# Reworked edge-routing, first-LayerNorm and FFN-weight-load schedule in the graph-attention layer

A Trainium2 kernel in raw Bass, reviewed for correctness before it was run.

## The reference

~~~python
import numpy as np
import jax
import jax.numpy as jnp
def _softmax(x, axis=-1):
    return jax.nn.softmax(x, axis=axis)
def _gelu(x):
    return jax.nn.gelu(x, approximate=True)
def _silu(x):
    return jax.nn.silu(x)
def _sigmoid(x):
    return jax.nn.sigmoid(x)
def _layernorm(x, axis=-1, eps=1e-05):
    m = jnp.mean(x, axis=axis, keepdims=True)
    v = jnp.var(x, axis=axis, keepdims=True)
    return (x - m) / jnp.sqrt(v + eps)
def _scatter_add(tgt, idx, src, axis=0):
    return tgt.at[idx].add(src)
def _segment_sum(src, seg, n):
    return jax.ops.segment_sum(src, seg, n)
kernel_name = 'mk_gps_d1_gnn_r32_6d92fe'
def setup_inputs(seed: int=0):
    np.random.seed(seed)
    _w = jnp.asarray
    def _rec_inputs():
        import jax
        import jax.numpy as jnp
        _gk = jax.random.key(seed)
        x = -0.0003019 + 1 * jax.random.normal(jax.random.fold_in(_gk, 1), (625, 1024), jnp.float32)
        src = jax.random.randint(jax.random.fold_in(_gk, 2), (10000,), 0, 625, jnp.int32)
        dst = jax.random.randint(jax.random.fold_in(_gk, 3), (10000,), 0, 625, jnp.int32)
        _o = jnp.argsort(dst, stable=True)
        src = src[_o]
        dst = dst[_o]
        return (x, src, dst)
    x, src, dst = _rec_inputs()
    def _L0_gnn_setup():
        import jax, jax.numpy as jnp
        import numpy as np
        N, IN_FEAT, OUT_FEAT, HEADS, E = (625, 1024, 256, 4, 10000)
        NEG_SLOPE = 0.2
        key = jax.random.key(seed)
        k1, k2, k3, k4, k5, k6 = jax.random.split(key, 6)
        h = jax.random.normal(k1, (N, IN_FEAT), dtype=jnp.float32)
        src = jax.random.randint(k2, (E,), 0, N, dtype=jnp.int32)
        dst = jax.random.randint(k3, (E,), 0, N, dtype=jnp.int32)
        W = jax.random.normal(k4, (HEADS, IN_FEAT, OUT_FEAT), dtype=jnp.float32) * (1.0 / np.sqrt(IN_FEAT))
        a_l = jax.random.normal(k5, (HEADS, OUT_FEAT), dtype=jnp.float32) * (1.0 / np.sqrt(OUT_FEAT))
        a_r = jax.random.normal(k6, (HEADS, OUT_FEAT), dtype=jnp.float32) * (1.0 / np.sqrt(OUT_FEAT))
        return {'h': h, 'W': W, 'a_l': a_l, 'a_r': a_r, 'src': src, 'dst': dst}
    _L0_gnn_all = _L0_gnn_setup()
    _L0_gnn_in = {k: v for k, v in _L0_gnn_all.items() if k in ('W', 'a_l', 'a_r')}
    del _L0_gnn_all
    def _L0_mix_setup():
        import jax, jax.numpy as jnp
        import numpy as np
        B, S, D_MODEL, N_HEADS = (4, 256, 1024, 16)
        D_K = D_MODEL // N_HEADS
        key = jax.random.key(seed)
        k1, k2, k3 = jax.random.split(key, 3)
        x = jax.random.normal(k1, (B, S, D_MODEL), dtype=jnp.float32)
        w_qkv = jax.random.normal(k2, (D_MODEL, 3 * D_MODEL), dtype=jnp.float32) * (1.0 / np.sqrt(D_MODEL))
        w_o = jax.random.normal(k3, (D_MODEL, D_MODEL), dtype=jnp.float32) * (1.0 / np.sqrt(D_MODEL))
        return {'x': x, 'w_qkv': w_qkv, 'w_o': w_o}
    _L0_mix_all = _L0_mix_setup()
    _L0_mix_in = {k: v for k, v in _L0_mix_all.items() if k in ('w_qkv', 'w_o')}
    del _L0_mix_all
    def _L0_ffn_setup():
        import jax, jax.numpy as jnp
        import numpy as np
        IN_FEATURES = 1024
        OUT_FEATURES = 1024
        B, S = (8, 128)
        key = jax.random.key(seed)
        kx, kw = jax.random.split(key)
        x = jax.random.normal(kx, (B, S, IN_FEATURES), dtype=jnp.float32)
        weight = jax.random.normal(kw, (OUT_FEATURES, IN_FEATURES), dtype=jnp.float32) * 0.1
        bias = jnp.zeros((OUT_FEATURES,), dtype=jnp.float32)
        return {'x': x, 'weight': weight, 'bias': bias}
    _L0_ffn_all = _L0_ffn_setup()
    _L0_ffn_in = {k: v for k, v in _L0_ffn_all.items() if k in ('weight', 'bias')}
    del _L0_ffn_all
    return {'x': x, 'src': src, 'dst': dst, 'L0_gnn_W': _L0_gnn_in['W'], 'L0_gnn_a_l': _L0_gnn_in['a_l'], 'L0_gnn_a_r': _L0_gnn_in['a_r'], 'L0_mix_w_qkv': _L0_mix_in['w_qkv'], 'L0_mix_w_o': _L0_mix_in['w_o'], 'L0_ffn_weight': _L0_ffn_in['weight'], 'L0_ffn_bias': _L0_ffn_in['bias']}
def reference(x, src, dst, L0_gnn_W, L0_gnn_a_l, L0_gnn_a_r, L0_mix_w_qkv, L0_mix_w_o, L0_ffn_weight, L0_ffn_bias):
    import jax
    import jax.numpy as jnp
    def _L0_gnn_ref(h, W, a_l, a_r, src, dst):
        import jax, jax.numpy as jnp
        import numpy as np
        N, IN_FEAT, OUT_FEAT, HEADS, E = (625, 1024, 256, 4, 10000)
        NEG_SLOPE = 0.2
        z = jnp.einsum('ni,hif->nhf', h, W)
        el = jnp.einsum('nhf,hf->nh', z, a_l)
        er = jnp.einsum('nhf,hf->nh', z, a_r)
        e = jax.nn.leaky_relu(el[src] + er[dst], NEG_SLOPE)
        m = jax.ops.segment_max(e, dst, num_segments=N)
        ex = jnp.exp(e - m[dst])
        s = jax.ops.segment_sum(ex, dst, num_segments=N)
        alpha = ex / s[dst]
        out = jax.ops.segment_sum(alpha[:, :, None] * z[src], dst, num_segments=N)
        return out.reshape(N, HEADS * OUT_FEAT)
    def _L0_mix_ref(x, w_qkv, w_o):
        import jax, jax.numpy as jnp
        import numpy as np
        B, S, D_MODEL, N_HEADS = (4, 256, 1024, 16)
        D_K = D_MODEL // N_HEADS
        b, s, dm = x.shape
        h, d = (N_HEADS, D_K)
        qkv = (x @ w_qkv).reshape(b, s, 3, h, d)
        q, k, v = (qkv[:, :, 0], qkv[:, :, 1], qkv[:, :, 2])
        q = jax.nn.elu(q) + 1.0
        k = jax.nn.elu(k) + 1.0
        kv = jnp.einsum('bnhd,bnhf->bhdf', k, v)
        k_sum = k.sum(axis=1)
        numerator = jnp.einsum('bnhd,bhdf->bnhf', q, kv)
        denominator = jnp.einsum('bnhd,bhd->bnh', q, k_sum)[..., None] + 1e-06
        attn = (numerator / denominator).reshape(b, s, dm)
        return attn @ w_o
    def _L0_ffn_ref(x, weight, bias):
        import jax, jax.numpy as jnp
        import numpy as np
        IN_FEATURES = 1024
        OUT_FEATURES = 1024
        B, S = (8, 128)
        w_scale = jnp.mean(jnp.abs(weight))
        q_weight = jnp.sign(weight) * (jnp.abs(weight) > 0.5 * w_scale).astype(weight.dtype)
        i_scale = jnp.max(jnp.abs(x)) / 127.0
        q_input = jnp.clip(jnp.round(x / i_scale), -128.0, 127.0)
        out = jnp.einsum('bsk,ok->bso', q_input, q_weight) * w_scale * i_scale
        out = out + bias
        return out
    xn = _layernorm(x, axis=-1)
    x = x + _L0_gnn_ref(xn, L0_gnn_W, L0_gnn_a_l, L0_gnn_a_r, src, dst) + _L0_mix_ref(xn[None], L0_mix_w_qkv, L0_mix_w_o)[0]
    x = x + _L0_ffn_ref(_layernorm(x, axis=-1)[None], L0_ffn_weight, L0_ffn_bias)[0]
    return x
_drawn_inputs = setup_inputs
def setup_inputs(seed=0):
    import zlib
    import numpy as np
    out = dict(_drawn_inputs(seed))
    spreads = {'L0_ffn_bias': (0.0, 0.1)}
    factors = {}
    for name, (base, spread) in spreads.items():
        noise = np.random.default_rng([zlib.crc32(name.encode()), seed]).standard_normal(out[name].shape)
        drawn = base * np.exp(spread * noise) if base else spread * noise
        out[name] = jnp.asarray(drawn.astype(out[name].dtype))
    for name, factor in factors.items():
        out[name] = (out[name] * factor).astype(out[name].dtype)
    return out
~~~

## The kernel before

This version passed the check below.

Parts that the change does not touch are left out, as marked.

~~~python
import concourse.bass as bass
from concourse import mybir
from contextlib import ExitStack
def gps_layer(nc, x, edges, a_lr, weights, ffn_weights, bias, out):
    f32, f32r, bf16 = mybir.dt.float32, mybir.dt.float32r, mybir.dt.bfloat16
    f16, i16, i32, fp8 = mybir.dt.float16, mybir.dt.int16, mybir.dt.int32, mybir.dt.float8e4
    ALU, ACT = mybir.AluOpType, mybir.ActivationFunctionType
    AX = mybir.AxisListType
    ds = bass.ds
    N, D = x.shape
    P = 125
    NT = N // P
    KT = D // 128
    HEADS, F = 4, 256
    CH = 512
    DK, PAIR = 64, 128
    NPAIR = D // PAIR
    HP = NPAIR // 2
    E = edges.shape[1]
    ET = E // P
    QUAD = 4
    assert NT * P == N and ET * P == E
    SPART = (N + 2) // 3
    NB = NT * 3
    UT = 2
    USLOTS = UT * 128
    UNITS = (E + NB * (USLOTS - 1)) // USLOTS
    TILES = UNITS * UT
    ULOAD = 4
    UPAD = (UNITS + ULOAD - 1) // ULOAD * ULOAD
    BATCH = 8
    NROUTE = ET // BATCH
    NOH = (TILES + BATCH - 1) // BATCH
    RSLOTS = 4
    OHSLOTS = 7
    CODE0 = 1024
    assert CODE0 + P * SPART < 0x7C00 and 2 * SPART <= 512 and NT == 5 and ET % BATCH == 0
    MAGIC = 12582912.0
    NEG = -1.0e38
    NEG_FLOOR = -4.0e37
    SLOPE, LN_EPS, DEN_EPS = 0.2, 1e-5, 1e-6
    Z_CH, KV_CH = 2, 4
    N1 = N // 2 // 2 * 2
    HALVES = [(slice(0, N1), slice(0, N1)), (slice(N1 - N % 2, N), slice(N1, N))]
    ELS = 4
    RQ = (Z_CH + KV_CH) * KT
    UPS = 2 * NT
    NU = D // CH * KT
    ctx = ExitStack()
    with ctx:
        base = (nc.sbuf_base + 31) // 32 * 32
        AREA = 60480
        RAW, WHI, WLO = 126016, 134208, 142400
        KVO, CNT, MSK, ELB, GAT = 150592, 154752, 161024, 167296, 172320
        PHI, TERN, TMP, FRAW, IOTA, END = 174752, 184992, 193184, 203424, 207520, 208800
        ctx.enter_context(nc.sbuf_tensor("arena", [128, END], mybir.dt.uint8))
        def at(name, shape, dtype, offset):
            return nc.alloc_sbuf_tensor_at(name, shape, dtype, offset=base + offset)
        def sb(name, shape, dtype=f32):
            return ctx.enter_context(nc.sbuf_tensor(name, shape, dtype))
# ... lines 61 to 76 left out
        row_tot = at("row_tot", [P, NB], f16, AREA + 18752)
        bucket = at("bucket", [P, 8, NB], f32, AREA + 18784)
        below = at("below", [P, P], f16, AREA + 19264)
        ones_h = at("ones_h", [P, P], f16, AREA + 19520)
        unit_b = at("unit_b", [P, UPAD, NB], f32, AREA + 19776)
        unit_t = at("unit_t", [P, 4, UPAD], f32, AREA + 23136)
        route_p = at("route_p", [P, RSLOTS, 2, 128, 4], f16, AREA + 24064)
        route_c = at("route_c", [P, RSLOTS, 2, TILES, 4], f16, AREA + 32256)
        alr = at("alr", [P, 2, D], f32, TERN)
        HOME = AREA + 61568
        count_iota = at("count_iota", [128, SPART, 4], f16, HOME)
        unit_col = at("unit_col", [P, UPAD], i32, HOME + 1696)
        slot_v = at("slot_v", [128, TILES], f16, HOME + 1920)
        slot_f = at("slot_f", [128, 2, TILES], f32, HOME + 2144)
        slot_d = at("slot_d", [128, TILES], f16, HOME + 3008)
        slot_s = at("slot_s", [128, TILES], f16, HOME + 3232)
        OH_AT = [AREA + 40960 + 5376 * i for i in range(3)] + [CNT + 5376 * i for i in range(3)] + [GAT + 4224]
        onehot_d = [at(f"onehot_d{i}", [128, 2, P, 4], f16, o) for i, o in enumerate(OH_AT)]
        onehot_s = [at(f"onehot_s{i}", [128, 2, SPART, 4], f16, o + 2016) for i, o in enumerate(OH_AT)]
        wo_hi = at("wo_hi", [128, KT, D], f32r, AREA)
        wo_lo = at("wo_lo", [128, KT, D], f32r, AREA + 32768)
        w_raw = at("w_raw", [128, QUAD, CH], f32, RAW)
        w_hi = at("w_hi", [128, QUAD, CH], f32r, WHI)
        w_lo = at("w_lo", [128, QUAD, CH], f32r, WLO)
        tern = at("tern", [128, KT, D], fp8, TERN)
# ... lines 102 to 138 left out
        ps = ctx.enter_context(nc.psum_tensor("ps", [128, 8, 512], f32))
        pt_ps = ps[:, 5:8, :].rearrange("p b (c q) -> p (b c) q", q=128)
        AGG = 7
        def sem(name):
            return ctx.enter_context(nc.semaphore(name))
# ... lines 144 to 187 left out
        LNB = 10
        PARTS = [(0, CH), (CH, D)]
        LAST_PARTS = [(0, CH), (CH, CH + CH // 2), (CH + CH // 2, D)]
        NUNIT = HEADS * NT
        UNIT_STEPS = [5, 6, 7, 9, 10, 11, 12, 13, 14, 15]
        PHI_UNIT = UNIT_STEPS.index(KT + 1)
        EL_STEP = 1
# ... lines 195 to 202 left out
        NSTREAM = RQ + 2 * NU
        EARLY = RQ + QUAD
        PB = [3, 3, 2]
# ... lines 206 to 213 left out
        def _(sp):
            CUTS = [(0, P // 16 * 16), (P // 16 * 16, P)]
# ... lines 216 to 218 left out
            for t in range(NT):
                for lo, hi in CUTS:
                    sp.dma_start(x_sb[lo:hi, t, :], x[t * P + lo:t * P + hi, :]).then_inc(x_in[t], 16)
            for s in range(QUAD):
                sp.dma_start(w_raw[:, s, :], weights[s]).then_inc(raw_in[s], 16)
            def load_quad(q):
                for s in range(QUAD):
                    sp.wait_ge(w_ready, q * QUAD + (s + 1 - QUAD))
                    sp.dma_start(w_raw[:, s, :], weights[ds(q * QUAD + s, 1)].rearrange("a p n -> p (a n)"))\
                      .then_inc(raw_in[s], 16)
            for s in range(2):
                sp.dma_start(f_raw[:, s, :], ffn_weights[s]).then_inc(f_in[s], 16)
            for lo, hi in CUTS:
                sp.dma_start(alr[lo:hi, :, :], bass.AP(a_lr.tensor, 0, [[0, hi - lo], [D, 2], [1, D]])).then_inc(alr_in, 16)
            QA = EARLY // QUAD + 1
            assert QA % 2 == 0 and NSTREAM % (2 * QUAD) == 0
            for k in range(KT - 1):
                sp.wait_ge(w_ready, k + 1)
                sp.dma_start(w_raw[:, k % QUAD, :], weights[QUAD + k]).then_inc(raw_in[k % QUAD], 16)
                for s in range(2):
                    sp.wait_ge(f_abs, 2 * k + s + 1)
                    sp.dma_start(f_raw[:, s, :], ffn_weights[2 * k + 2 + s]).then_inc(f_in[s], 16)
            sp.wait_ge(w_ready, KT)
            sp.dma_start(w_raw[:, QUAD - 1, :], weights[QUAD + KT - 1]).then_inc(raw_in[QUAD - 1], 16)
            with sp.Fori(KT // QUAD + 1, QA) as q:
                load_quad(q)
            for s in range(2):
                sp.wait_ge(el_ps, 2 * 2)
                sp.dma_start(f_raw[:, s, :], ffn_weights[s]).then_inc(f_in[s], 16)
            with sp.Fori(QA // 2, NSTREAM // QUAD // 2) as h:
                for s in range(2):
                    load_quad(h * 2 + s)
                    u = h * 2 + (s + 2 - QA)
                    sp.wait_ge(f_tern, u - 1)
                    sp.dma_start(f_raw[:, s, :], ffn_weights[ds(u, 1)].rearrange("a p n -> p (a n)"))\
                      .then_inc(f_in[s], 16)
            for u in range(2 + NSTREAM // QUAD - QA, NU):
                sp.wait_ge(f_tern, u - 1)
                sp.dma_start(f_raw[:, u % 2, :], ffn_weights[u]).then_inc(f_in[u % 2], 16)
            sp.wait_ge(q_done, 1)
            for lo, hi in CUTS:
                sp.dma_start(bias_sb[lo:hi, :], bass.AP(bias.tensor, 0, [[0, hi - lo], [1, D]])).then_inc(bias_in, 16)
            for t in range(NT):
                for i, (lo, hi) in enumerate(parts_of(t)):
                    sp.wait_ge(y_ready, 2 * t + i + 1)
                    for r0, r1 in CUTS:
                        sp.dma_start(out[t * P + r0:t * P + r1, lo:hi], x_sb[r0:r1, t, lo:hi]).then_inc(stored, 16)
            sp.wait_ge(stored, 2 * 16 * (2 * NT + 1))
        @block.gpsimd
        def _(pool):
            pool.memset(zeros[:], 0.0).then_inc(zeros_in, 1)
            pool.iota(bucket_iota[:], [[1, NB], [0, ET]], base=0, channel_multiplier=0,
                      allow_small_or_imprecise_dtypes=True).then_inc(consts, 1)
            pool.memset(ones[:], 1.0).then_inc(consts, 1)
            pool.memset(ones_h[:], 1.0).then_inc(consts, 1)
            pool.memset(ident[:], 0.0).then_inc(consts, 1)
            pool.wait_ge(consts, 4)
            pool.affine_select(out=below[:], in_=ones_h[:], compare_op=ALU.is_gt, fill=0.0, base=0,
                               pattern=[[1, P]], channel_multiplier=-1).then_inc(consts, 1)
            pool.affine_select(out=ident[:], in_=ident[:], compare_op=ALU.not_equal, fill=1.0, base=0,
                               pattern=[[-1, 128]], channel_multiplier=1).then_inc(consts, 1)
            pool.iota(count_iota[:], [[1, SPART], [0, 4]], base=0, channel_multiplier=0,
                      allow_small_or_imprecise_dtypes=True).then_inc(consts, 1)
            pool.memset(kv_blocks[:], 0.0).then_inc(kv_zero, 1)
            def lo_quad(q):
                for s in range(QUAD):
                    pool.wait_ge(w_hi_ready, q * QUAD + (s + 1))
                    pool.tensor_tensor(w_lo[:, s, :], w_raw[:, s, :], w_hi[:, s, :].bitcast(f32),
                                       ALU.subtract).then_inc(w_ready, 1)
            with pool.Fori(0, EARLY // QUAD) as q:
                lo_quad(q)
            def lo_q(i):
                pool.wait_ge(w_hi_ready, stream_q(i) + 1)
                pool.tensor_tensor(w_lo[:, i % QUAD, :], w_raw[:, stream_q(i) % QUAD, :],
                                   w_hi[:, i % QUAD, :].bitcast(f32), ALU.subtract).then_inc(w_ready, 1)
            def lo_o(i):
                c, k = i // KT, i % KT
                pool.wait_ge(w_hi_ready, stream_o(i) + 1)
                pool.tensor_tensor(wo_lo[:, k, c * CH:(c + 1) * CH], w_raw[:, stream_o(i) % QUAD, :],
                                   wo_hi[:, k, c * CH:(c + 1) * CH].bitcast(f32),
                                   ALU.subtract).then_inc(w_ready, 1)
            for i in range(NU):
                lo_o(i)
                if i + QUAD < NU:
                    lo_q(i + QUAD)
            pool.wait_ge(bias_in, 2 * 16)
            for t in range(NT):
                pool.wait_ge(centred_in, t + 1)
                pool.tensor_tensor(x_sb[:, t, :], x_sb[:, t, :], bias_sb[:], ALU.add).then_inc(biased, 1)
        @block.scalar
        def _(act):
            def hi_unit(slot):
                act.activation(w_hi[:, slot, :], w_raw[:, slot, :], ACT.Copy).then_inc(w_hi_ready, 1)
            def row(t):
                act.wait_ge(ln_s, 5 * t + 5)
                act.activation(ln[:, t, 1:2], ln[:, t, 0:1], ACT.Sqrt).then_inc(ln_std, 1)
                if t >= 2:
                    act.wait_ge(row_t, 2 * (t - 1))
                act.activation(rows[:, t % 2, :], x_sb[:, t, :], ACT.Identity, bias=ln[:, t, 7:8]).then_inc(row_mid, 1)
                act.wait_ge(row_mid, t + 1)
                act.wait_ge(ln_r, 4 * (t + 1))
                act.activation(rows[:, t % 2, :], rows[:, t % 2, :], ACT.Identity, scale=ln[:, t, 6:7])\
                   .then_inc(row_ready, 1)
            def split_rows(t):
                for b in range(2):
                    act.wait_ge(row_t, 2 * t + b + 1)
                    act.activation(act_hi[:, 4 * b:4 * b + 4, t * P:(t + 1) * P], row_ps(t, b),
                                   ACT.Copy).then_inc(act_hi_in, 1)
            def abs_of(u):
                act.wait_ge(f_in[u % 2], 16 * (u // 2 + 1))
                act.activation(f_raw[:, u % 2, :], f_raw[:, u % 2, :], ACT.Abs,
                               accum_out=abs_sum[:, u:u + 1]).then_inc(f_abs, 1)
            row(0)
            row(1)
            for t in range(NT):
                split_rows(t)
                if t == 0:
                    for s in range(QUAD):
                        act.wait_ge(raw_in[s], 16)
                        hi_unit(s)
                if t + 2 < NT:
                    row(t + 2)
            def step_split(ci, k, q):
                s = k % QUAD
                act.wait_ge(raw_in[s], q * 16 + 16)
                if k < KT - 1:
                    act.wait_ge(w_used, ci * (KT - 1) + (k + 1))
                else:
# ... lines 347 to 367 left out
            for nt in range(NT):
                act.activation(counts[:, nt, :2 * SPART], ps[:P, nt, :2 * SPART], ACT.Copy).then_inc(count_out, 1)
            for b in range(3):
                n = min(2, NT - 2 * b)
# ... lines 372 to 383 left out
            def exps_of(u, un):
                b = u % 2
                act.wait_ge(st, un * 6 + 6)
                act.wait_ge(pr, un * 2 + 1)
                act.activation(exp_a[:], score[:, b, :], ACT.Exp, bias=sm[:, u, 2:3]).then_inc(exps, 1)
                act.activation(exp_b[:], score[:, b, :], ACT.Exp, bias=sm[:, u, 3:4], scale=SLOPE).then_inc(exps, 1)
            with act.Fori(0, 2) as j:
                for g in range(2 * KT):
# ... lines 392 to 418 left out
            def hi_at(dst, pos):
                act.wait_ge(raw_in[pos % QUAD], 16 * (pos // QUAD + 1))
                act.activation(dst, w_raw[:, pos % QUAD, :], ACT.Copy).then_inc(w_hi_ready, 1)
            def hi_q(i):
                if i + QUAD < NU:
# ... lines 424 to 446 left out
            def second_ln(t):
                act.wait_ge(ln_b, LNB * t + 2)
                act.activation(ln[:, t, 1:2], ln[:, t, 0:1], ACT.Sqrt).then_inc(ln_std, 1)
                act.wait_ge(ln_b, LNB * t + 5)
                act.activation(centred[:, t, :], x_sb[:, t, :], ACT.Identity, bias=ln[:, t, 7:8]).then_inc(centred_in, 1)
            for t in range(NT):
                if t > 0:
# ... lines 454 to 458 left out
            def round_rows(t, h):
# ... lines 460 to 462 left out
                act.activation(quant_rows[:, t % 2, h * CH:(h + 1) * CH], rows[:, t % 2, h * CH:(h + 1) * CH],
                               ACT.Copy, bias=-MAGIC).then_inc(rounded, 1)
            def copy_quant_t(t, b):
                act.wait_ge(quant_ps, 2 * t + b + 1)
# ... lines 467 to 482 left out
        def _(dve):
            def rstd_step(i, c, signal, n, stride=1):
                if i > 0:
                    dve.wait_ge(signal, n + stride * (i - 1) + 1)
# ... lines 487 to 496 left out
            def buckets():
                dve.wait_ge(edges_in, 2 * 16)
                dve.tensor_scalar(edge_t[:, 0, :], e_dst, 1.0 / P, 0.5 / P - 0.5, ALU.mult, ALU.add).then_inc(edge, 1)
                dve.tensor_scalar(edge_t[:, 1, :], e_src, 1.0 / SPART, 0.5 / SPART - 0.5, ALU.mult, ALU.add).then_inc(edge, 1)
                dve.wait_ge(edge, 2)
                dve.tensor_scalar(edge_t[:, 2, :], edge_t[:, 0, :], MAGIC, MAGIC, ALU.add, ALU.subtract).then_inc(edge, 1)
# ... lines 503 to 512 left out
                dve.memset(upto[:, 0:1], 0.0).then_inc(edge, 1)
                dve.wait_ge(edge, 9)
                dve.wait_ge(consts, 7)
                dve.tensor_tensor(member.rearrange("p (b e) -> p b e", e=ET), bucket_iota[:],
                                  edge_c.rearrange("p (o e) -> p o e", o=1).broadcast_to([P, NB, ET]),
                                  ALU.is_equal).then_inc(edge, 1)
                dve.wait_ge(edge, 10)
                dve.tensor_tensor_scan(upto[:, 1:], member[:], member[:], 0.0, ALU.add, ALU.max).then_inc(edge, 1)
                dve.wait_ge(edge, 11)
                dve.tensor_tensor(row_tot[:], upto[:, ET::ET], upto[:, 0:NB * ET:ET], ALU.subtract).then_inc(masks, 1)
            def codes():
                dve.tensor_scalar(edge_t[:, 7, :], e_dst, float(SPART), float(CODE0), ALU.mult, ALU.add).then_inc(edge, 1)
                dve.wait_ge(edge, 12)
                dve.scalar_tensor_tensor(edge_t[:, 8, :], edge_t[:, 2, :], -float(P * SPART), edge_t[:, 7, :],
# ... lines 527 to 532 left out
            def places():
                before, total = ps[:P, 7, :NB], ps[:P, 7, NB:2 * NB]
                b = [bucket[:, i, :] for i in range(8)]
                dve.wait_ge(totals, 1)
                dve.tensor_scalar(b[0], total, 1.0 / USLOTS, 0.5 - 0.5 / USLOTS, ALU.mult, ALU.add).then_inc(ranked, 1)
                dve.wait_ge(ranked, 1)
                dve.tensor_scalar(b[1], b[0], MAGIC, MAGIC, ALU.add, ALU.subtract).then_inc(ranked, 1)
                dve.wait_ge(ranked, 2)
                dve.tensor_tensor_scan(b[2], b[1], b[1], 0.0, ALU.add, ALU.max).then_inc(ranked, 1)
                dve.tensor_tensor(b[3], before, upto[:, 0:NB * ET:ET], ALU.subtract).then_inc(ranked, 1)
                dve.wait_ge(ranked, 4)
                dve.tensor_tensor(b[4], b[2], b[1], ALU.subtract).then_inc(ranked, 1)
# ... lines 545 to 562 left out
                dve.scalar_tensor_tensor(edge_p[:], edge_c[:], -128.0, edge_t[:, 0, :], ALU.mult, ALU.add).then_inc(ranked, 1)
            def unit_columns():
                u = [unit_t[:, i, :] for i in range(4)]
                dve.tensor_tensor(unit_b[:], bucket[:, 2, :].rearrange("p (o b) -> p o b", o=1).broadcast_to([P, UPAD, NB]),
                                  count_iota[:P, :UPAD, 0:1].broadcast_to([P, UPAD, NB]), ALU.is_le).then_inc(ranked, 1)
                dve.wait_ge(ranked, 14)
                dve.reduce_sum(u[0], unit_b[:], axis=AX.X).then_inc(ranked, 1)
                dve.wait_ge(ranked, 15)
                dve.tensor_scalar(u[0], u[0], float(NB - 1), None, ALU.min).then_inc(ranked, 1)
                dve.wait_ge(ranked, 16)
                dve.tensor_scalar(u[1], u[0], 0.5, -0.25, ALU.mult, ALU.add).then_inc(ranked, 1)
                dve.tensor_scalar(u[2], u[0], float(SPART), None, ALU.mult).then_inc(ranked, 1)
                dve.wait_ge(ranked, 18)
                dve.tensor_scalar(u[3], u[1], MAGIC, MAGIC, ALU.add, ALU.subtract).then_inc(ranked, 1)
                dve.wait_ge(ranked, 19)
                dve.scalar_tensor_tensor(unit_col[:], u[3], float(512 - 2 * SPART), u[2], ALU.mult, ALU.add).then_inc(cols_ready, 1)
            def route_onehots(i):
                slot = i % RSLOTS
                if i >= RSLOTS:
                    dve.wait_ge(route_used, i - RSLOTS + 1)
                def of(t, n):
                    return t[:, BATCH * i:BATCH * (i + 1)].rearrange("p (g o t) -> p g o t", o=1, t=4).broadcast_to([P, 2, n, 4])
                def counted(n):
                    return count_iota[:P, :n, :].rearrange("p (o n) t -> p o n t", o=1).broadcast_to([P, 2, n, 4])
                dve.tensor_tensor(route_p[:, slot], counted(128), of(edge_p, 128), ALU.is_equal).then_inc(routes, 1)
                dve.tensor_tensor(route_c[:, slot], counted(TILES), of(edge_c, TILES), ALU.is_equal).then_inc(routes, 1)
                dve.wait_ge(routes, 3 * i + 2)
                dve.tensor_tensor(route_c[:, slot], route_c[:, slot], of(edge_v.bitcast(f16), TILES), ALU.mult).then_inc(routes, 1)
            def decode():
                dve.wait_ge(route_used, NROUTE)
                dve.tensor_copy(slot_v[:], ps[:, 7, :TILES]).then_inc(slots, 1)
                dve.wait_ge(slots, 1)
                dve.tensor_scalar(slot_f[:, 0, :], slot_v.bitcast(i16)[:], -float(CODE0), None, ALU.add).then_inc(slots, 1)
                dve.wait_ge(slots, 2)
                dve.tensor_scalar(slot_f[:, 1, :], slot_f[:, 0, :], 1.0 / SPART, 0.5 / SPART - 0.5, ALU.mult, ALU.add).then_inc(slots, 1)
                dve.wait_ge(slots, 3)
                dve.tensor_scalar(slot_d[:], slot_f[:, 1, :], MAGIC, MAGIC, ALU.add, ALU.subtract).then_inc(slots, 1)
                dve.wait_ge(slots, 4)
                dve.scalar_tensor_tensor(slot_s[:], slot_d[:], -float(SPART), slot_f[:, 0, :], ALU.mult, ALU.add).then_inc(slots, 1)
                dve.wait_ge(slots, 5)
            def count_onehots(i):
                slot, g = i % OHSLOTS, min(BATCH, TILES - BATCH * i) // 4
                if i >= OHSLOTS:
                    dve.wait_ge(oh_used, i - OHSLOTS + 1)
                def of(t, n):
                    return t[:, BATCH * i:BATCH * i + 4 * g].rearrange("p (g o t) -> p g o t", o=1, t=4).broadcast_to([128, g, n, 4])
                def counted(n):
                    return count_iota[:, :n, :].rearrange("p (o n) t -> p o n t", o=1).broadcast_to([128, g, n, 4])
                dve.tensor_tensor(onehot_d[slot][:, :g], counted(P), of(slot_d, P), ALU.is_equal).then_inc(oh_ready, 1)
                dve.tensor_tensor(onehot_s[slot][:, :g], counted(SPART), of(slot_s, SPART), ALU.is_equal).then_inc(oh_ready, 1)
            def statistics(t):
                dve.wait_ge(x_in[t], 2 * 16)
                for h in range(2):
                    dve.bn_stats(bn[:, h, :], x_sb[:, t, h * CH:(h + 1) * CH]).then_inc(ln_s, 1)
                dve.wait_ge(ln_s, 5 * t + 2)
                dve.bn_aggr(mv[:], bn[:, :2, :].rearrange("p a b -> p (a b)")).then_inc(ln_s, 1)
                dve.wait_ge(ln_s, 5 * t + 3)
                dve.tensor_scalar(ln[:, t, 0:1], mv[:, 1:2], LN_EPS, None, ALU.add).then_inc(ln_s, 1)
                dve.tensor_scalar(ln[:, t, 7:8], mv[:, 0:1], -1.0, None, ALU.mult).then_inc(ln_s, 1)
            def root(t):
                dve.wait_ge(ln_std, t + 1)
                for i in range(4):
                    rstd_step(i, ln[:, t, :], ln_r, 4 * t)
            def split_lo(t):
                for b in range(2):
                    sl = (slice(None), slice(4 * b, 4 * b + 4), slice(t * P, (t + 1) * P))
                    dve.wait_ge(act_hi_in, 2 * t + b + 1)
                    dve.tensor_tensor(act_lo[sl], row_ps(t, b), act_hi[sl].bitcast(f32), ALU.subtract).then_inc(act_ready, 1)
            buckets()
            statistics(0)
            statistics(1)
            root(0)
            statistics(2)
            root(1)
            split_lo(0)
            for t in range(1, NT):
                if t + 2 < NT:
                    statistics(t + 2)
                if t + 1 < NT:
                    root(t + 1)
                split_lo(t)
            codes()
            places()
            unit_columns()
            dve.wait_ge(row_t, 2 * NT)
            dve.sem_inc(z_used, NT)
            dve.wait_ge(edge, 15)
            for i in range(NROUTE):
                route_onehots(i)
            decode()
            def take_z(c):
                for nt in range(NT):
                    for a in range(2):
                        for side in range(2):
                            if a == 0 and side == 0:
                                dve.wait_ge(bank_free, c * NT + (nt + 1))
# ... lines 659 to 668 left out
            def diagonals(j):
                for a in range(2):
# ... lines 671 to 673 left out
                    dve.tensor_tensor(diag[:, a, :, :],
                                      ident[:P, :P].rearrange("p (a q) -> p a q", a=1).broadcast_to([P, NT, P]),
                                      elr[:, :, col:col + 1].broadcast_to([P, NT, P]), ALU.mult).then_inc(diag_ready, 1)
            def scale_of():
                dve.wait_ge(fs_ps, 1)
# ... lines 679 to 683 left out
            OH_A = OHSLOTS // 2
# ... lines 685 to 688 left out
            take_z(0)
            dve.wait_ge(f_abs, NU)
            dve.reduce_sum(abs_sum[:, NU:NU + 1], abs_sum[:, :NU], axis=AX.X).then_inc(fscale, 1)
            for i in range(OH_A, OHSLOTS):
                count_onehots(i)
# ... lines 694 to 705 left out
            def phi_min(j, nt):
                dve.wait_ge(bank_free, (j * 2 + Z_CH) * NT + (nt + 1))
                dve.tensor_scalar(k_sb[:, nt, :], tmp[:, nt, :], 0.0, None, ALU.min).then_inc(k_min, 1)
            def phi_end(j, nt):
                dve.wait_ge(k_exp, j * NT + (nt + 1))
# ... lines 711 to 745 left out
            def add_gat(u, j):
# ... lines 747 to 754 left out
                dve.scalar_tensor_tensor(x_sb[:, dt, cols], ps[:P, AGG, :F], rsum[:, u:u + 1],
                                         x_sb[:, dt, cols], ALU.mult, ALU.add).then_inc(agg_free, 1)
            with dve.Fori(0, 2) as j:
                dve.wait_ge(up, 1)
# ... lines 759 to 783 left out
            def ternary(u):
                b, c, k = u % 2, u // KT, u % KT
                dve.wait_ge(f_in[b], 16 * ((NU + u) // 2 + 1))
                if u >= 2:
                    dve.wait_ge(f_tern, u - 1)
# ... lines 789 to 794 left out
            def attention(t, parts):
# ... lines 796 to 802 left out
                for b in parts:
# ... lines 804 to 808 left out
                    for h in range(2):
                        dve.tensor_tensor(dst[:, :, h * DK:(h + 1) * DK], src[:, :, h * DK:(h + 1) * DK],
                                          dv[:, :, h:h + 1].broadcast_to([P, n, DK]), ALU.mult).then_inc(attn_ready, 1)
            def num_of(b):
                return ps[:P, 7 - b, :PB[b] * (PAIR + 2)].rearrange("p (r f) -> p r f", f=PAIR + 2)
# ... lines 814 to 823 left out
            for r in range(NPAIR):
# ... lines 825 to 831 left out
                for h, (_, kept) in enumerate(HALVES):
                    dve.wait_ge(q_done, 2 * r + h + 1)
                    dve.tensor_scalar(q_t[:, r, kept], q_ps(r, h), 0.0, None,
                                      ALU.min).then_inc(q_min, 1)
                for h, (_, kept) in enumerate(HALVES):
                    dve.wait_ge(q_exp, 2 * r + h + 1)
                    dve.scalar_tensor_tensor(q_t[:, r, kept], q_ps(r, h), 1.0,
                                             q_t[:, r, kept], ALU.add, ALU.max).then_inc(q_ready, 1)
            def minimum(t, i):
                lo, hi = parts_of(t)[i]
                dve.tensor_reduce(extremes[:, t, 2 * i + 1:2 * i + 2], x_sb[:, t, lo:hi], axis=AX.X,
                                  op=ALU.min).then_inc(x1, 1)
            def second_ln(t):
                parts = parts_of(t)
# ... lines 846 to 877 left out
                dve.tensor_reduce(c[:, 8:9], extremes[:, t, :2 * np_], axis=AX.X, op=ALU.max,
                                  apply_absolute_value=True).then_inc(ln_b, 1)
                rstd_step(2, c, ln_b, n + 3, 2)
                dve.wait_ge(ln_b, n + 8)
# ... lines 882 to 904 left out
            dve.wait_ge(gm, 3)
            dve.tensor_scalar(ln[:, :, 5], ln[:, :, 6], scales[:P, 4:5], None, ALU.mult).then_inc(gm, 1)
            dve.wait_ge(gm, 4)
            def quantise(t):
                for step, h in [(0, 0), (1, 0), (0, 1), (1, 1)] if t == 0 else [(0, 0), (0, 1), (1, 0), (1, 1)]:
                    half = slice(h * CH, (h + 1) * CH)
                    if step == 0:
                        dve.wait_ge(centred_in, t + 1)
                        dve.tensor_scalar(rows[:, t % 2, half], centred[:, t, half],
                                          ln[:, t, 5:6], 127.0, ALU.mult, ALU.min).then_inc(held, 1)
                    else:
                        dve.wait_ge(held, 2 * t + h + 1)
# ... lines 917 to 936 left out
        def _(pe):
# ... lines 938 to 944 left out
            def row_transposes(t):
                pe.wait_ge(row_ready, t + 1)
                for b in range(2):
                    if t >= 2:
                        pe.wait_ge(act_ready, 2 * (t - 2) + b + 1)
                    for c in range(4):
                        last = pe.transpose(row_ps(t, b)[:, c, :],
                                            rows[:, t % 2, (4 * b + c) * 128:(4 * b + c + 1) * 128], ident[:P, :P])
                    last.then_inc(row_t, 1)
            def route(i):
                slot = i % RSLOTS
                pe.wait_ge(routes, 3 * i + 3)
                for j in range(BATCH):
                    g, t = j // 4, j % 4
                    last = pe.matmul(ps[:, 7, :TILES], route_p[:, slot, g, :, t], route_c[:, slot, g, :, t],
                                     start=i == 0 and j == 0, stop=i == NROUTE - 1 and j == BATCH - 1)
                last.then_inc(route_used, 1)
            def load_units(g):
                return nc.values_load_multi_w_load_instructions(
                    unit_col[0:1, ULOAD * g:ULOAD * (g + 1)], engines=[mybir.EngineType.PE],
                    min_val=0, max_val=7 * 512 + SPART,
                    skip_runtime_bounds_check_because="VectorE bounds the bucket at NB - 1")[1]
            pe.wait_ge(zeros_in, 1)
            keep_clock(6)
            pe.wait_ge(consts, 7)
            pe.wait_ge(masks, 1)
            pe.matmul(ps[:P, 7, :NB], below[:], row_tot[:], start=True, stop=True)
            pe.matmul(ps[:P, 7, NB:2 * NB], ones_h[:], row_tot[:], start=True, stop=True).then_inc(totals, 1)
            for t in range(NT):
                row_transposes(t)
            def step(ci, k, unit_no, slot):
                pe.wait_ge(w_ready, unit_no)
                for nt in range(NT):
                    if isinstance(ci, int) and ci == 0:
# ... lines 979 to 985 left out
                    if k == KT - 1:
                        last.then_inc(proj_done, 1)
                if k < KT - 1:
                    last.then_inc(w_used, 1)
            for k in range(KT):
                step(0, k, k + 1, k % QUAD)
                if k >= 4:
                    route(2 * (k - 4))
                    route(2 * (k - 4) + 1)
            unit_at = []
            for k in range(KT):
                step(1, k, KT + k + 1, k % QUAD)
                if k == 0:
                    route(NROUTE - 2)
                    route(NROUTE - 1)
                    pe.wait_ge(cols_ready, 1)
                elif k == KT - 2:
                    pe.wait_ge(fscale, 1)
                    pe.wait_ge(slots, 1)
                    pe.matmul(ps[:, 7, 0:1], ones[:], abs_sum[:, NU:NU + 1], start=True, stop=True).then_inc(fs_ps, 1)
                unit_at += load_units(k)
            flat = ps[:P].rearrange("p b n -> p (b n)")
            for b in (5, 6, 7, 0, 1, 2, 3, 4):
                if b == 7:
                    pe.wait_ge(fscale, 2)
                elif b < NT:
                    pe.wait_ge(bank_free, NT + b + 1)
                pe.matmul(ps[:P, b, :2 * SPART], zeros[:, :P], zeros[:, :2 * SPART], start=True, stop=False)
            for u in range(UNITS):
                if u % ULOAD == 0 and u // ULOAD >= KT:
                    unit_at += load_units(u // ULOAD)
                for i in range(u * UT, (u + 1) * UT):
                    if i % BATCH == 0:
                        pe.wait_ge(oh_ready, 2 * (i // BATCH) + 2)
                    slot, g, t = i // BATCH % OHSLOTS, i % BATCH // 4, i % 4
                    last = pe.matmul(flat[:, ds(unit_at[u], SPART)], onehot_d[slot][:, g, :, t], onehot_s[slot][:, g, :, t],
                                     start=False, stop=False)
                    if i % BATCH == BATCH - 1:
                        last.then_inc(oh_used, 1)
                unit_at[u] = None
            for b in range(8):
                pe.matmul(ps[:P, b, :2], zeros[:, :P], zeros[:, :2], start=False, stop=True).then_inc(count_done, 1)
            pe.sem_inc(kv_done, 1)
            pe.sem_inc(agg_done, 1)
# ... lines 1030 to 1100 left out
            for i in range(NU):
                r, slot = i // 2, i % QUAD
                pe.wait_ge(w_ready, stream_q(i) + 1)
                for c in range(4):
                    k = 4 * (i % 2) + c
# ... lines 1106 to 1124 left out
            def product(t, i, k0, k1):
                lo, hi = parts_of(t)[i]
                for k in range(k0, k1):
                    if t == 0:
                        pe.wait_ge(w_ready, stream_o(lo // CH * KT + k) + 1)
                    if k % 4 == 0:
                        pe.wait_ge(attn_lo, 2 * t + k // 4 + 1)
# ... lines 1132 to 1169 left out
            pe.matmul(ps[:P, 4, :P], amax[:, NT - 1:NT].broadcast_to([P, P]), ident[:P, :P],
                      start=True, stop=True).then_inc(gm_ps, 1)
            def quant_transposes(t, b):
                pe.wait_ge(rounded, 1 + 2 * t + b + 1)
# ... lines 1174 to 1233 left out
def kernel(x, src, dst, L0_gnn_W, L0_gnn_a_l, L0_gnn_a_r, L0_mix_w_qkv, L0_mix_w_o, L0_ffn_weight, L0_ffn_bias):
# ... lines 1235 to 1243 left out
    args = [nc.dram_tensor(k, v.shape, mybir.dt.from_np(v.dtype), kind="ExternalInput").ap()
            for k, v in arrays.items()]
    out = nc.dram_tensor("out_0", x.shape, mybir.dt.float32, kind="ExternalOutput").ap()
# ... lines 1247 to 1250 left out
~~~

## The change

The change shortens the kernel's front end. The one-hot tiles are regrouped in pairs instead of fours. The first LayerNorm becomes one fused ScalarE pass, using a precomputed `-mean * rstd` in `ln[:, t, 8:9]`. The FFN weight stream for the absolute sum is issued from ScalarE's own queue, so the sync engine runs one uniform quad loop. The edge prefix sums, totals matmuls and unit-column computation move later, so row transposes start sooner and `route_onehots` no longer queues behind `unit_columns`.

~~~diff
--- before.py
+++ after.py
@@ -27,9 +27,10 @@
     UNITS = (E + NB * (USLOTS - 1)) // USLOTS
     TILES = UNITS * UT
     ULOAD = 4
     UPAD = (UNITS + ULOAD - 1) // ULOAD * ULOAD
-    BATCH = 8
+    BATCH, TWO = 8, 2
+    BG = BATCH // TWO
     NROUTE = ET // BATCH
     NOH = (TILES + BATCH - 1) // BATCH
     RSLOTS = 4
     OHSLOTS = 7
@@ -79,21 +80,21 @@
         below = at("below", [P, P], f16, AREA + 19264)
         ones_h = at("ones_h", [P, P], f16, AREA + 19520)
         unit_b = at("unit_b", [P, UPAD, NB], f32, AREA + 19776)
         unit_t = at("unit_t", [P, 4, UPAD], f32, AREA + 23136)
-        route_p = at("route_p", [P, RSLOTS, 2, 128, 4], f16, AREA + 24064)
-        route_c = at("route_c", [P, RSLOTS, 2, TILES, 4], f16, AREA + 32256)
+        route_p = at("route_p", [P, RSLOTS, BG, 128, TWO], f16, AREA + 24064)
+        route_c = at("route_c", [P, RSLOTS, BG, TILES, TWO], f16, AREA + 32256)
         alr = at("alr", [P, 2, D], f32, TERN)
         HOME = AREA + 61568
-        count_iota = at("count_iota", [128, SPART, 4], f16, HOME)
+        count_iota = at("count_iota", [128, SPART, TWO], f16, HOME)
         unit_col = at("unit_col", [P, UPAD], i32, HOME + 1696)
         slot_v = at("slot_v", [128, TILES], f16, HOME + 1920)
         slot_f = at("slot_f", [128, 2, TILES], f32, HOME + 2144)
         slot_d = at("slot_d", [128, TILES], f16, HOME + 3008)
         slot_s = at("slot_s", [128, TILES], f16, HOME + 3232)
         OH_AT = [AREA + 40960 + 5376 * i for i in range(3)] + [CNT + 5376 * i for i in range(3)] + [GAT + 4224]
-        onehot_d = [at(f"onehot_d{i}", [128, 2, P, 4], f16, o) for i, o in enumerate(OH_AT)]
-        onehot_s = [at(f"onehot_s{i}", [128, 2, SPART, 4], f16, o + 2016) for i, o in enumerate(OH_AT)]
+        onehot_d = [at(f"onehot_d{i}", [128, BG, P, TWO], f16, o) for i, o in enumerate(OH_AT)]
+        onehot_s = [at(f"onehot_s{i}", [128, BG, SPART, TWO], f16, o + 2016) for i, o in enumerate(OH_AT)]
         wo_hi = at("wo_hi", [128, KT, D], f32r, AREA)
         wo_lo = at("wo_lo", [128, KT, D], f32r, AREA + 32768)
         w_raw = at("w_raw", [128, QUAD, CH], f32, RAW)
         w_hi = at("w_hi", [128, QUAD, CH], f32r, WHI)
@@ -231,17 +232,9 @@
             for lo, hi in CUTS:
                 sp.dma_start(alr[lo:hi, :, :], bass.AP(a_lr.tensor, 0, [[0, hi - lo], [D, 2], [1, D]])).then_inc(alr_in, 16)
             QA = EARLY // QUAD + 1
             assert QA % 2 == 0 and NSTREAM % (2 * QUAD) == 0
-            for k in range(KT - 1):
-                sp.wait_ge(w_ready, k + 1)
-                sp.dma_start(w_raw[:, k % QUAD, :], weights[QUAD + k]).then_inc(raw_in[k % QUAD], 16)
-                for s in range(2):
-                    sp.wait_ge(f_abs, 2 * k + s + 1)
-                    sp.dma_start(f_raw[:, s, :], ffn_weights[2 * k + 2 + s]).then_inc(f_in[s], 16)
-            sp.wait_ge(w_ready, KT)
-            sp.dma_start(w_raw[:, QUAD - 1, :], weights[QUAD + KT - 1]).then_inc(raw_in[QUAD - 1], 16)
-            with sp.Fori(KT // QUAD + 1, QA) as q:
+            with sp.Fori(1, QA) as q:
                 load_quad(q)
             for s in range(2):
                 sp.wait_ge(el_ps, 2 * 2)
                 sp.dma_start(f_raw[:, s, :], ffn_weights[s]).then_inc(f_in[s], 16)
@@ -276,9 +269,9 @@
             pool.affine_select(out=below[:], in_=ones_h[:], compare_op=ALU.is_gt, fill=0.0, base=0,
                                pattern=[[1, P]], channel_multiplier=-1).then_inc(consts, 1)
             pool.affine_select(out=ident[:], in_=ident[:], compare_op=ALU.not_equal, fill=1.0, base=0,
                                pattern=[[-1, 128]], channel_multiplier=1).then_inc(consts, 1)
-            pool.iota(count_iota[:], [[1, SPART], [0, 4]], base=0, channel_multiplier=0,
+            pool.iota(count_iota[:], [[1, SPART], [0, TWO]], base=0, channel_multiplier=0,
                       allow_small_or_imprecise_dtypes=True).then_inc(consts, 1)
             pool.memset(kv_blocks[:], 0.0).then_inc(kv_zero, 1)
             def lo_quad(q):
                 for s in range(QUAD):
@@ -309,17 +302,16 @@
         def _(act):
             def hi_unit(slot):
                 act.activation(w_hi[:, slot, :], w_raw[:, slot, :], ACT.Copy).then_inc(w_hi_ready, 1)
             def row(t):
+                if t >= 2:
+                    act.wait_ge(row_t, 2 * (t - 1))
+                act.wait_ge(ln_r, 5 * (t + 1))
+                act.activation(rows[:, t % 2, :], x_sb[:, t, :], ACT.Identity, bias=ln[:, t, 8:9], scale=ln[:, t, 6:7])\
+                   .then_inc(row_ready, 1)
+            def root(t):
                 act.wait_ge(ln_s, 5 * t + 5)
                 act.activation(ln[:, t, 1:2], ln[:, t, 0:1], ACT.Sqrt).then_inc(ln_std, 1)
-                if t >= 2:
-                    act.wait_ge(row_t, 2 * (t - 1))
-                act.activation(rows[:, t % 2, :], x_sb[:, t, :], ACT.Identity, bias=ln[:, t, 7:8]).then_inc(row_mid, 1)
-                act.wait_ge(row_mid, t + 1)
-                act.wait_ge(ln_r, 4 * (t + 1))
-                act.activation(rows[:, t % 2, :], rows[:, t % 2, :], ACT.Identity, scale=ln[:, t, 6:7])\
-                   .then_inc(row_ready, 1)
             def split_rows(t):
                 for b in range(2):
                     act.wait_ge(row_t, 2 * t + b + 1)
                     act.activation(act_hi[:, 4 * b:4 * b + 4, t * P:(t + 1) * P], row_ps(t, b),
@@ -327,18 +319,22 @@
             def abs_of(u):
                 act.wait_ge(f_in[u % 2], 16 * (u // 2 + 1))
                 act.activation(f_raw[:, u % 2, :], f_raw[:, u % 2, :], ACT.Abs,
                                accum_out=abs_sum[:, u:u + 1]).then_inc(f_abs, 1)
-            row(0)
-            row(1)
+                if u + 2 < NU:
+                    act.wait_ge(f_abs, u + 1)
+                    act.dma_start(f_raw[:, u % 2, :], ffn_weights[u + 2]).then_inc(f_in[u % 2], 16)
+            root(0)
+            root(1)
             for t in range(NT):
+                row(t)
+                if t + 2 < NT:
+                    root(t + 2)
                 split_rows(t)
-                if t == 0:
+                if t == 2:
                     for s in range(QUAD):
                         act.wait_ge(raw_in[s], 16)
                         hi_unit(s)
-                if t + 2 < NT:
-                    row(t + 2)
             def step_split(ci, k, q):
                 s = k % QUAD
                 act.wait_ge(raw_in[s], q * 16 + 16)
                 if k < KT - 1:
@@ -515,8 +511,9 @@
                 dve.wait_ge(consts, 7)
                 dve.tensor_tensor(member.rearrange("p (b e) -> p b e", e=ET), bucket_iota[:],
                                   edge_c.rearrange("p (o e) -> p o e", o=1).broadcast_to([P, NB, ET]),
                                   ALU.is_equal).then_inc(edge, 1)
+            def row_sums():
                 dve.wait_ge(edge, 10)
                 dve.tensor_tensor_scan(upto[:, 1:], member[:], member[:], 0.0, ALU.add, ALU.max).then_inc(edge, 1)
                 dve.wait_ge(edge, 11)
                 dve.tensor_tensor(row_tot[:], upto[:, ET::ET], upto[:, 0:NB * ET:ET], ALU.subtract).then_inc(masks, 1)
@@ -580,11 +577,11 @@
                 slot = i % RSLOTS
                 if i >= RSLOTS:
                     dve.wait_ge(route_used, i - RSLOTS + 1)
                 def of(t, n):
-                    return t[:, BATCH * i:BATCH * (i + 1)].rearrange("p (g o t) -> p g o t", o=1, t=4).broadcast_to([P, 2, n, 4])
+                    return t[:, BATCH * i:BATCH * (i + 1)].rearrange("p (g o t) -> p g o t", o=1, t=TWO).broadcast_to([P, BG, n, TWO])
                 def counted(n):
-                    return count_iota[:P, :n, :].rearrange("p (o n) t -> p o n t", o=1).broadcast_to([P, 2, n, 4])
+                    return count_iota[:P, :n, :].rearrange("p (o n) t -> p o n t", o=1).broadcast_to([P, BG, n, TWO])
                 dve.tensor_tensor(route_p[:, slot], counted(128), of(edge_p, 128), ALU.is_equal).then_inc(routes, 1)
                 dve.tensor_tensor(route_c[:, slot], counted(TILES), of(edge_c, TILES), ALU.is_equal).then_inc(routes, 1)
                 dve.wait_ge(routes, 3 * i + 2)
                 dve.tensor_tensor(route_c[:, slot], route_c[:, slot], of(edge_v.bitcast(f16), TILES), ALU.mult).then_inc(routes, 1)
@@ -600,15 +597,15 @@
                 dve.wait_ge(slots, 4)
                 dve.scalar_tensor_tensor(slot_s[:], slot_d[:], -float(SPART), slot_f[:, 0, :], ALU.mult, ALU.add).then_inc(slots, 1)
                 dve.wait_ge(slots, 5)
             def count_onehots(i):
-                slot, g = i % OHSLOTS, min(BATCH, TILES - BATCH * i) // 4
+                slot, g = i % OHSLOTS, min(BATCH, TILES - BATCH * i) // TWO
                 if i >= OHSLOTS:
                     dve.wait_ge(oh_used, i - OHSLOTS + 1)
                 def of(t, n):
-                    return t[:, BATCH * i:BATCH * i + 4 * g].rearrange("p (g o t) -> p g o t", o=1, t=4).broadcast_to([128, g, n, 4])
+                    return t[:, BATCH * i:BATCH * i + TWO * g].rearrange("p (g o t) -> p g o t", o=1, t=TWO).broadcast_to([128, g, n, TWO])
                 def counted(n):
-                    return count_iota[:, :n, :].rearrange("p (o n) t -> p o n t", o=1).broadcast_to([128, g, n, 4])
+                    return count_iota[:, :n, :].rearrange("p (o n) t -> p o n t", o=1).broadcast_to([128, g, n, TWO])
                 dve.tensor_tensor(onehot_d[slot][:, :g], counted(P), of(slot_d, P), ALU.is_equal).then_inc(oh_ready, 1)
                 dve.tensor_tensor(onehot_s[slot][:, :g], counted(SPART), of(slot_s, SPART), ALU.is_equal).then_inc(oh_ready, 1)
             def statistics(t):
                 dve.wait_ge(x_in[t], 2 * 16)
@@ -621,9 +618,11 @@
                 dve.tensor_scalar(ln[:, t, 7:8], mv[:, 0:1], -1.0, None, ALU.mult).then_inc(ln_s, 1)
             def root(t):
                 dve.wait_ge(ln_std, t + 1)
                 for i in range(4):
-                    rstd_step(i, ln[:, t, :], ln_r, 4 * t)
+                    rstd_step(i, ln[:, t, :], ln_r, 5 * t)
+                dve.wait_ge(ln_r, 5 * t + 4)
+                dve.tensor_tensor(ln[:, t, 8:9], ln[:, t, 7:8], ln[:, t, 6:7], ALU.mult).then_inc(ln_r, 1)
             def split_lo(t):
                 for b in range(2):
                     sl = (slice(None), slice(4 * b, 4 * b + 4), slice(t * P, (t + 1) * P))
                     dve.wait_ge(act_hi_in, 2 * t + b + 1)
@@ -633,23 +632,27 @@
             statistics(1)
             root(0)
             statistics(2)
             root(1)
+            statistics(3)
             split_lo(0)
-            for t in range(1, NT):
-                if t + 2 < NT:
-                    statistics(t + 2)
-                if t + 1 < NT:
-                    root(t + 1)
-                split_lo(t)
+            root(2)
+            statistics(4)
+            split_lo(1)
+            root(3)
+            split_lo(2)
+            root(4)
+            split_lo(3)
+            split_lo(4)
+            row_sums()
             codes()
             places()
-            unit_columns()
             dve.wait_ge(row_t, 2 * NT)
             dve.sem_inc(z_used, NT)
             dve.wait_ge(edge, 15)
             for i in range(NROUTE):
                 route_onehots(i)
+            unit_columns()
             decode()
             def take_z(c):
                 for nt in range(NT):
                     for a in range(2):
@@ -954,9 +957,9 @@
             def route(i):
                 slot = i % RSLOTS
                 pe.wait_ge(routes, 3 * i + 3)
                 for j in range(BATCH):
-                    g, t = j // 4, j % 4
+                    g, t = j // TWO, j % TWO
                     last = pe.matmul(ps[:, 7, :TILES], route_p[:, slot, g, :, t], route_c[:, slot, g, :, t],
                                      start=i == 0 and j == 0, stop=i == NROUTE - 1 and j == BATCH - 1)
                 last.then_inc(route_used, 1)
             def load_units(g):
@@ -966,11 +969,8 @@
                     skip_runtime_bounds_check_because="VectorE bounds the bucket at NB - 1")[1]
             pe.wait_ge(zeros_in, 1)
             keep_clock(6)
             pe.wait_ge(consts, 7)
-            pe.wait_ge(masks, 1)
-            pe.matmul(ps[:P, 7, :NB], below[:], row_tot[:], start=True, stop=True)
-            pe.matmul(ps[:P, 7, NB:2 * NB], ones_h[:], row_tot[:], start=True, stop=True).then_inc(totals, 1)
             for t in range(NT):
                 row_transposes(t)
             def step(ci, k, unit_no, slot):
                 pe.wait_ge(w_ready, unit_no)
@@ -988,8 +988,12 @@
                 if k < KT - 1:
                     last.then_inc(w_used, 1)
             for k in range(KT):
                 step(0, k, k + 1, k % QUAD)
+                if k == 1:
+                    pe.wait_ge(masks, 1)
+                    pe.matmul(ps[:P, 7, :NB], below[:], row_tot[:], start=True, stop=True)
+                    pe.matmul(ps[:P, 7, NB:2 * NB], ones_h[:], row_tot[:], start=True, stop=True).then_inc(totals, 1)
                 if k >= 4:
                     route(2 * (k - 4))
                     route(2 * (k - 4) + 1)
             unit_at = []
@@ -997,28 +1001,30 @@
                 step(1, k, KT + k + 1, k % QUAD)
                 if k == 0:
                     route(NROUTE - 2)
                     route(NROUTE - 1)
+                elif k == 1:
                     pe.wait_ge(cols_ready, 1)
                 elif k == KT - 2:
                     pe.wait_ge(fscale, 1)
                     pe.wait_ge(slots, 1)
                     pe.matmul(ps[:, 7, 0:1], ones[:], abs_sum[:, NU:NU + 1], start=True, stop=True).then_inc(fs_ps, 1)
-                unit_at += load_units(k)
+                if k > 0:
+                    unit_at += load_units(k - 1)
             flat = ps[:P].rearrange("p b n -> p (b n)")
             for b in (5, 6, 7, 0, 1, 2, 3, 4):
                 if b == 7:
                     pe.wait_ge(fscale, 2)
                 elif b < NT:
                     pe.wait_ge(bank_free, NT + b + 1)
                 pe.matmul(ps[:P, b, :2 * SPART], zeros[:, :P], zeros[:, :2 * SPART], start=True, stop=False)
             for u in range(UNITS):
-                if u % ULOAD == 0 and u // ULOAD >= KT:
+                if u % ULOAD == 0 and u // ULOAD >= KT - 1:
                     unit_at += load_units(u // ULOAD)
                 for i in range(u * UT, (u + 1) * UT):
                     if i % BATCH == 0:
                         pe.wait_ge(oh_ready, 2 * (i // BATCH) + 2)
-                    slot, g, t = i // BATCH % OHSLOTS, i % BATCH // 4, i % 4
+                    slot, g, t = i // BATCH % OHSLOTS, i % BATCH // TWO, i % TWO
                     last = pe.matmul(flat[:, ds(unit_at[u], SPART)], onehot_d[slot][:, g, :, t], onehot_s[slot][:, g, :, t],
                                      start=False, stop=False)
                     if i % BATCH == BATCH - 1:
                         last.then_inc(oh_used, 1)
~~~

## The check

The check is the build for the chip, then a run in the instruction-level simulator with its race detector on. The run must end, and the outputs must be finite and agree with the reference within bounds. The ways it can end:

A. it passes
B. a data race: two accesses to the same memory (SBUF, PSUM or DRAM) that nothing orders, a PSUM bank conflict among them
C. a semaphore race: a wait that different increments can meet, or an increment or clear that is not ordered with a wait and can change what the wait sees
D. deadlock or hang: instructions wait on each other for ever, whether the build finds the cycle, the simulator stops, or the run times out
E. NaN or inf turns up in an output or on the way
F. wrong values: finite, but they differ from the reference by more than the check allows
G. a read of memory that was never written or still holds another tile's data, or an access out of bounds
H. the build refuses the kernel: no space, an operand or instruction that the hardware rules do not allow, or a check of the builder such as low-precision accumulation
I. the chip stops the program with an error

## The review, before the run

Sizes: ET = 80, NB = 15, UNITS = 54, TILES = 108, UPAD = 56, NROUTE = 10, NU = 16, QA = 14.

**Pair layout.** `route_p`, `route_c` and the one-hots keep their byte sizes. `onehot_d` takes 4·125·2·2 = 2000 bytes, under the 2016 offset. `onehot_s` takes 3344, ending at 5360 of 5376. The last batch has 4 tiles, so g = 2, and PE's `i % BATCH // TWO` matches. `count_iota` shrinks and every reader follows. Safe.

**Weight stream.** `sp.Fori(1, QA)` gives waits `q*4 + s - 3`. For q = 1, 2 these are 1..8 on slots 0..3, the same as the removed loop. Safe.

**f_raw / f_in.** `abs_of(u)` waits for `f_abs >= u+1` before its DMA overwrites the slot. Loads 2..15 are all issued, so each `f_in` still reaches 128 before the second pass. SP's later loads wait on `el_ps`, which PE raises after `fscale`, and DVE raises that after `f_abs >= 16`. The two issuers are ordered.

**LayerNorm.** `ln_r` rises 5 per row. `rstd_step` uses base `5*t`, the product waits for `5*t + 4`, and ScalarE waits for `5*(t+1)`. `ln[:, t, 7:8]` is covered through `ln_s` and `ln_std`. Column 8 appears to exist, since `second_ln` writes `c[:, 8:9]`. The fused scale and bias is numerically harmless.

**Deadlock walk.** ScalarE's `root(t+2)` before `split_rows(t)` needs `statistics(t+2)`, which DVE issues before `split_lo(t)` for t = 0, 1, 2. `row(t)` needs DVE's `root(t)`, also issued before the blocking `split_lo(t-1)`. The totals matmuls follow `step(0, 1)`. `places()` waits for them, and the first `route` comes only after `step(0, 4)`. `route_onehots(9)` needs `route_used` 6, reached after `step(0, 6)`. `cols_ready` is waited on after `step(1, 1)`, and nothing DVE needs before it sits later in PE's stream. No cycle found.

**Unit loads.** k = 1..7 loads groups 0..6, which is 28 units. The later loop resumes at group 7. Safe.

**Bank 7.** Totals are read by `places()` before PE can see `routes >= 3`. The routing sum is copied out before `slots` 1. Safe.

**DVE reordering, `places()` to `route_onehots()`.** This place deserves the least trust. The last instruction of `places()` is `dve.scalar_tensor_tensor(edge_p[:], edge_c[:], -128.0, ...).then_inc(ranked, 1)`. `unit_columns()` issues `unit_b` and then waits for `ranked` 14, so the `edge_p` write is increment 13.

In the old order `unit_columns()` ran next. Its `dve.wait_ge(ranked, 14)` could pass only once the `edge_p` write had completed. That was the first visible wait covering the write, and nothing in `unit_columns()` uses `edge_p`.

Now `unit_columns()` runs after the routing loop. Between the write and its reader stand only `dve.wait_ge(row_t, 2 * NT)`, `dve.sem_inc(z_used, NT)` and `dve.wait_ge(edge, 15)`:
- `row_t` comes from PE transposes.
- `edge` 15 belongs to `codes()`, issued before `places()`.
- The `sem_inc` is not attached to the `edge_p` instruction and is no completion signal for it.

`route_onehots(0)` then immediately executes `dve.tensor_tensor(route_p[:, slot], counted(128), of(edge_p, 128), ALU.is_equal)`. For i = 0 there is not even a `route_used` wait. This is a read of 125 × 80 elements just written by the preceding VectorE compute instruction, with no semaphore between them.

Program order does not close this. The Trainium skill's "VectorE: DVE Perf Modes" page says the pipeline drain does not make a same-engine read-after-write safe without a semaphore. The kernel acts on that rule elsewhere, for example `routes, 3 * i + 2` before re-reading `route_c`, and the new `ln_r, 5 * t + 4`. A race detector should report the `edge_p` write against this read. A `dve.wait_ge(ranked, 13)` before the loop would restore the order.

`edge_c` and `edge_v` do not have this problem: `edge_c` is itself an input of the `edge_p` instruction, and `edge_v` is covered by `edge` 15.

Chances: A 9%, B 83%, C 2%, D 2%, E 0.5%, F 1.5%, G 1%, H 1%, I 0%.

Forecast: B

## The result

The version failed with a data race.

~~~text
RaceCondition: Single-core race (core 0)
READ(edge_p_64) without proper synchronization with prior op WRITE(edge_p_64) which is DVE instruction #89, but this READ is only synchronized with DVE instructions through #88.
Prior Instruction I-1414 : DVE TensorScalarPtr wait:S[ranked]>=12 out=[dt.float16@edge_p_64_set:[[80, 125], [1, 80]]] in=[dt.float16@edge_c_63_set:[[80, 125], [1, 80]], -128, dt.float32@edge_t_60_set:[[800, 125], [1, 80]]] op0=AluOpType.mult reverse0=False op1=AluOpType.add reverse1=False apply_transpose=False is_tensor_scalar_addr=False is_scalar_tensor_tensor=True is_tensor_tensor_scan=False negate_second_output=False  update:S[ranked]++1
Current Instruction I-1418 : DVE TensorTensor wait:S[edge]>=15 out=[dt.float16@route_p_71_set:[[4096, 125], [1, 1024]]] in=[dt.float16@count_iota_74_set:[[418, 125], [0, 4], [1, 256]], dt.float16@edge_p_64_set:[[80, 125], [2, 4], [0, 128], [1, 2]]] op=AluOpType.is_equal  update:S[routes]++1
~~~

## The repair

A later version passed the same check. Against the failing version:

~~~diff
--- before.py
+++ after.py
@@ -643,18 +643,19 @@
             root(4)
             split_lo(3)
             split_lo(4)
             row_sums()
             codes()
             places()
             dve.wait_ge(row_t, 2 * NT)
             dve.sem_inc(z_used, NT)
             dve.wait_ge(edge, 15)
+            dve.wait_ge(ranked, 13)
             for i in range(NROUTE):
                 route_onehots(i)
             unit_columns()
             decode()
             def take_z(c):
                 for nt in range(NT):
                     for a in range(2):
                         for side in range(2):
                             if a == 0 and side == 0:
~~~

## Why

The fault lies in where `unit_columns()` is called. The last instruction of `places()` is `dve.scalar_tensor_tensor(edge_p[:], edge_c[:], -128.0, ...).then_inc(ranked, 1)`. The tool prints it as I-1414, with `wait:S[ranked]>=12` and `S[ranked]++1`, so its completion is the 13th increment of `ranked`.

Before the change, `unit_columns()` ran next. It issued the `unit_b` comparison, which carries increment 14, and then `dve.wait_ge(ranked, 14)`. That wait cannot pass until the `edge_p` write has completed, so everything later in VectorE's stream was ordered behind the write. Nothing in `unit_columns()` uses `edge_p`, so the protection was a side effect of call order.

After the change, the order on VectorE is:

1. `places()` issues the `edge_p` write.
2. `dve.wait_ge(row_t, 2 * NT)` waits for PE's transposes.
3. `dve.sem_inc(z_used, NT)` raises a different semaphore, and no wait on it follows here.
4. `dve.wait_ge(edge, 15)` covers instructions of `buckets()`, `row_sums()` and `codes()`, all issued before `places()`.
5. `route_onehots(0)` issues `dve.tensor_tensor(route_p[:, slot], counted(128), of(edge_p, 128), ALU.is_equal)`.

None of these waits can be met by the increment on the `edge_p` write. The reported read, I-1418, carries `wait:S[edge]>=15`. In the code that wait stands directly before the loop, so this is trip i = 0. It has no `route_used` wait either, because `i >= RSLOTS` is false.

The message then follows. The write is DVE instruction #89, and the read is known to follow only instructions through #88. That bound fits the `ranked>=12` wait on #89 itself, though the lines that would confirm which instruction is #88 are left out.

The repair adds one line, `dve.wait_ge(ranked, 13)`, before the routing loop. It is a cure and does more than quiet the checker. The increment is attached to the writing instruction, so reaching 13 means the write is complete. The wait can always be met, because the 13 increments come from VectorE instructions issued before it. Increment 14 is issued only later, in `unit_columns()`, so it cannot stand in for the 13th. Since the wait stands ahead of the loop, it covers all NROUTE = 10 trips.

The repaired version passed with everything else unchanged. The pair layout, the fused LayerNorm, the `f_raw` loads from ScalarE, the delayed `row_sums()` and totals matmuls, and the shifted `load_units` therefore have nothing to do with the failure. The later position of `unit_columns()` is also sound once the wait is explicit. Moving the call back ahead of the loop should also restore the order, at the price of the intended reordering (not run).

The report shown names only this one pair.

## On a chip

It could do harm: the Trainium skill's "VectorE: DVE Perf Modes" page reports stale same-engine reads measured on trn2 when no semaphore or other Vector instruction stands between writer and reader, and here only waits and a `sem_inc` stand between. Stale `edge_p` values would give wrong routing one-hots. No chip run is shown, and the page's tile case was stale in the writer's last columns while trip 0 reads the first 8 of 80, so whether these particular bytes come back stale is open.

## The review in hindsight

The review was right in letter, buffer and instruction pair. The deciding step was to number the increments of `ranked`: "so the `edge_p` write is increment 13". It then asked which remaining wait could cover that number once `unit_columns()` had moved.

It listed each of the three operations left between writer and reader and closed each one separately, including that the `sem_inc` "is not attached to the `edge_p` instruction". It also refused to let program order on VectorE count as ordering. The line it proposed, `dve.wait_ge(ranked, 13)`, is the line of the repair.

One small flaw: it called the access "a read of 125 × 80 elements". The write has that size, but `of` slices `t[:, BATCH * i:BATCH * (i + 1)]`, so trip 0 reads 8 columns, as the tool's pattern `[2, 4], [0, 128], [1, 2]` shows. This does not affect the verdict, but it matters when judging how likely stale data is on a chip.

## What to carry to other kernels

When a block of code moves, list the semaphore waits inside it and ask which earlier writes they covered for code that follows, even where the block does not touch those buffers. For each write whose covering wait moved away, find the first reader on the same engine and, ahead of it, a wait that this write's own increment, or that of a later compute instruction on this engine, is needed to meet, or an explicit drain. On VectorE, program order does not replace such a wait: the race detector rejected it here, and the skill page reports stale reads on trn2.
